# A change to a kernel

A Trainium2 kernel in raw Bass. Each change is traced through the code before it is run; then its result is given, and at the end why.

## The inputs

From the reference program:

~~~python
kernel_name = 'mk_adj_preln_d1_adj_r2_8ef8c2'
_drawn_inputs = setup_inputs
def setup_inputs(seed: int=0):
    np.random.seed(seed)
    _w = jnp.asarray
    def _rec_inputs():
        import jax
        import jax.numpy as jnp
        _gk = jax.random.key(seed)
        x = 7.22e-05 + 1 * jax.random.normal(jax.random.fold_in(_gk, 1), (32, 256, 128), jnp.float32)
        _a = jax.random.bernoulli(jax.random.fold_in(_gk, 2), 0.0078125, (32, 256, 256))
        _af = _a.astype(jnp.float32)
        adj = _af
        _nm = jnp.ones((32, 256), dtype=bool)
        nodemask = jnp.where(_nm, 1.0, 0.0).astype(jnp.float32)
        return (x, adj, nodemask)
    x, adj, nodemask = _rec_inputs()
    def _L0_gnn_setup():
        import jax, jax.numpy as jnp
        import numpy as np
        B, N, D, C, L = (64, 256, 128, 128, 5)
        EDGE_P = 0.02
        def _gru_cell(m, h, w_ih, w_hh, b_ih, b_hh):
            gi = m @ w_ih.T + b_ih
            gh = h @ w_hh.T + b_hh
            i_r, i_z, i_n = jnp.split(gi, 3, axis=-1)
            h_r, h_z, h_n = jnp.split(gh, 3, axis=-1)
            r = jax.nn.sigmoid(i_r + h_r)
            z = jax.nn.sigmoid(i_z + h_z)
            n = jnp.tanh(i_n + r * h_n)
            return (1.0 - z) * n + z * h
        key = jax.random.key(seed)
        ks = jax.random.split(key, 8)
        x = jax.random.normal(ks[0], (B, N, D), dtype=jnp.float32)
        adj = (jax.random.uniform(ks[1], (B, N, N)) < EDGE_P).astype(jnp.float32)
        mask = jnp.ones((B, N), dtype=jnp.float32)
        s = 1.0 / np.sqrt(C).astype(np.float32)
        weight = jax.random.uniform(ks[2], (L, C, C), minval=-s, maxval=s, dtype=jnp.float32)
        w_ih = jax.random.uniform(ks[3], (3 * C, C), minval=-s, maxval=s, dtype=jnp.float32)
        w_hh = jax.random.uniform(ks[4], (3 * C, C), minval=-s, maxval=s, dtype=jnp.float32)
        b_ih = jax.random.uniform(ks[5], (3 * C,), minval=-s, maxval=s, dtype=jnp.float32)
        b_hh = jax.random.uniform(ks[6], (3 * C,), minval=-s, maxval=s, dtype=jnp.float32)
        return dict(x=x, adj=adj, mask=mask, weight=weight, w_ih=w_ih, w_hh=w_hh, b_ih=b_ih, b_hh=b_hh)
    _L0_gnn_all = _L0_gnn_setup()
    _L0_gnn_in = {k: v for k, v in _L0_gnn_all.items() if k in ('weight', 'w_ih', 'w_hh', 'b_ih', 'b_hh')}
    del _L0_gnn_all
    return {'x': x, 'adj': adj, 'nodemask': nodemask, 'L0_gnn_weight': _L0_gnn_in['weight'], 'L0_gnn_w_ih': _L0_gnn_in['w_ih'], 'L0_gnn_w_hh': _L0_gnn_in['w_hh'], 'L0_gnn_b_ih': _L0_gnn_in['b_ih'], 'L0_gnn_b_hh': _L0_gnn_in['b_hh']}
def setup_inputs(seed=0):
    import zlib
    import numpy as np
    out = dict(_drawn_inputs(seed))
    spreads = {}
    factors = {}
    for name, (base, spread) in spreads.items():
        noise = np.random.default_rng([zlib.crc32(name.encode()), seed]).standard_normal(out[name].shape)
        drawn = base * np.exp(spread * noise) if base else spread * noise
        out[name] = jnp.asarray(drawn.astype(out[name].dtype))
    for name, factor in factors.items():
        out[name] = (out[name] * factor).astype(out[name].dtype)
    return out
~~~

## The kernel

This version passes the check below. Lines that stand in the diff are not repeated here, as marked.

~~~python
from contextlib import ExitStack
import concourse.bass as bass
from concourse import mybir
FP32 = mybir.dt.float32
FP16 = mybir.dt.float16
I32 = mybir.dt.int32
ALU = mybir.AluOpType
ACT = mybir.ActivationFunctionType
AX = mybir.AxisListType
B, N, D, L = 32, 256, 128, 5
G3 = 3 * D
PAIRS = B // 2
COLS = 2 * N
LOG_PAIRS = PAIRS.bit_length() - 1
CH = COLS // 128
STEPS = L * PAIRS
GP = 4
LOG_GP = GP.bit_length() - 1
GSTEPS = L * GP
GLAST = GSTEPS - GP
PREP = 4
STRETCHES = [(False, -PREP, 0)]
# ... lines 23 to 28 stand in the diff
S_AGG = S_H * S_A
S_V = 2.0 ** 14
def gnn_program(nc, x, adj, nodemask, weight, w_ih, w_hh, b_ih, b_hh, out):
    x_v = x.rearrange("(t b) (k q) d -> t q (b k) d", b=2, q=128)
    adj_v = adj.rearrange("(t b) (k q) j -> t q (b k) j", b=2, q=128)
    out_v = out.rearrange("(t b) (k q) d -> t q (b k) d", b=2, q=128)
    mask_v = nodemask.rearrange("b (k q) -> (b k) q", q=128)
    ctx = ExitStack()
    with ctx:
        def sb(name, shape, dt):
            return ctx.enter_context(nc.sbuf_tensor(name, shape, dt))
        def pb(name, shape, dt=FP32):
            return ctx.enter_context(nc.psum_tensor(name, shape, dt))
        def sem(name):
            return ctx.enter_context(nc.semaphore(name))
        xs = sb("xs", [128, PAIRS, CH, D], FP32)
        h = sb("h", [128, PAIRS, COLS], FP32)
        hT = sb("hT", [128, PAIRS, 2, COLS], FP16)
        hN = sb("hN", [128, PAIRS, 2, CH, D], FP16)
        A = sb("A", [128, PAIRS, CH, N], FP16)
        VT = sb("VT", [128, L, 2, G3], FP16)
        WT = sb("WT", [128, 2, G3], FP16)
        ident = sb("ident", [128, 128], FP32)
        ones_row = sb("ones_row", [1, 128], FP32)
        minus_half = sb("minus_half", [128, CH], FP32)
        rows = sb("rows", [70, 128], FP32)
        mask_t = sb("mask_t", [128, 2 * B], FP32)
        bias = sb("bias", [128, 6], FP32)
        bias_r = sb("bias_r", [128, 1], FP32)
        bias_z = sb("bias_z", [128, 1], FP32)
        bias_hn = sb("bias_hn", [128, 1], FP32)
        w_max = sb("w_max", [128, 3], FP32)
        warm = sb("warm", [1, 1], FP32)
        top = sb("top", [1, 8], FP32)
        scales = sb("scales", [128, 3], FP32)
        adj_in = [sb(f"adj_in{i}", [128, CH, N], FP32) for i in range(2)]
        stats = [sb(f"stats{i}", [128, CH, 6], FP32) for i in range(2)]
        moments = [sb(f"moments{i}", [128, CH, 2], FP32) for i in range(2)]
        var_s = [sb(f"var_s{i}", [128, CH], FP32) for i in range(2)]
        minus_mean = [sb(f"minus_mean{i}", [128, CH], FP32) for i in range(2)]
        rstd = [sb(f"rstd{i}", [128, CH], FP32) for i in range(2)]
        shift = [sb(f"shift{i}", [128, CH], FP32) for i in range(2)]
        h0 = [sb(f"h0{i}", [128, CH, D], FP32) for i in range(2)]
        agg = [sb(f"agg{i}", [128, 2, COLS], FP16) for i in range(2)]
        ru = [sb(f"ru{i}", [128, COLS], FP32) for i in range(2)]
        z = [sb(f"z{i}", [128, COLS], FP32) for i in range(2)]
        n = [sb(f"n{i}", [128, COLS], FP32) for i in range(2)]
        zh = [sb(f"zh{i}", [128, COLS], FP32) for i in range(2)]
        raw = h[:, GP:PAIRS, :].rearrange("p a c -> p (a c)")
        w_raw = raw[:, 0:L * D].rearrange("p (l e) -> p l e", l=L)
        ih_raw = raw[:, 640:1024].rearrange("p (g e) -> p g e", g=3)
        hh_raw = raw[:, 1024:1408].rearrange("p (g e) -> p g e", g=3)
        ihT = raw[:, 1408:1792]
        wlT = raw[:, 1792:2432].rearrange("p (l d) -> p l d", l=L)
        y = [adj_in[1][:, 2 * i:2 * i + 2, :].rearrange("p a c -> p (a c)") for i in range(2)]
        p_r = pb("p_r", [128, COLS])
        p_z = pb("p_z", [128, COLS])
        p_in = pb("p_in", [128, COLS])
        p_hn = pb("p_hn", [128, COLS])
# ... lines 88 to 93 stand in the diff
        s_adj_in = sem("adj_in_sem")
        s_out = [sem(f"out_sent{i}") for i in range(2)]
        s_pool_own = sem("pool_own")
        s_ident = sem("ident_ready")
        s_ones = sem("ones_ready")
        s_dve_own = sem("dve_own")
        s_pe_setup = sem("pe_setup")
        s_setup_used = sem("setup_used")
        s_whi = sem("weights_hi")
        s_weights = sem("weights_ready")
        s_scales = sem("scales_ready")
        s_bias = sem("bias_ready")
        s_stats_own = sem("stats_own")
        s_moments = sem("moments_ready")
        s_var = sem("var_ready")
        s_rstd = sem("rstd_ready")
        s_shift = sem("shift_ready")
        s_x0 = sem("h0_ready")
        s_h0hi = sem("h0_hi_ready")
        s_h0lo = sem("h0_lo_ready")
        s_ht0 = sem("hT0_ready")
        s_h0 = sem("h0_in_h")
        s_a = sem("a_ready")
        s_agg = sem("agg_done")
        s_agghi = sem("agg_hi_ready")
        s_agglo = sem("agg_lo_ready")
        s_pr = sem("p_r_done")
        s_pz = sem("p_z_done")
        s_pin = sem("p_in_done")
        s_r = sem("r_ready")
        s_z = sem("z_ready")
        s_t = sem("t_ready")
        s_u = sem("u_ready")
        s_n = sem("n_ready")
        s_v = sem("v_own")
        s_zh = sem("zh_ready")
        s_hnew = sem("h_new_ready")
        s_hi = sem("hi_ready")
        s_lo = sem("lo_ready")
        s_hn = [sem(f"hN_ready{i}") for i in range(2)]
        s_ty = sem("ty_done")
# ... lines 135 to 140 stand in the diff
            if isinstance(count, int) and count <= 0:
                return
            eng.wait_ge(s, count)
        def group(k):
            return k // GSTEPS
        def slot(s, k):
            return (s & (GP - 1)) + GP * group(k)
        def half(s):
            return s >> 1
# ... lines 150 to 156 stand in the diff
            return s - GLAST * (group(k) + 1)
        def first(k):
            return real(k) and k % GSTEPS < GP
        def prepared(s, k, stage):
            if -PREP + stage <= k < GP - PREP + stage:
                return s + PREP - stage, (k + PREP - stage) % 2
            start = GSTEPS * group(k) + GP
            if k >= 0 and start <= k < STEPS - GSTEPS and k % GP == stage:
                return ((s - start) >> LOG_GP) + GP * (group(k) + 1), 0
            return None
        def before(q):
            return q - 1 if isinstance(q, int) and q < GP else q
        def run(eng, step):
            for loop, a, b in STRETCHES:
                if loop:
                    with eng.Fori(a // GP, b // GP) as i:
                        for k in range(GP):
                            step(i * GP + k, a + k)
                else:
                    for s in range(a, b):
                        step(s, s)
        @block.sync
        def _(sp):
            def pair_of(q):
                return nc.s_assert_within(q, 0, PAIRS - 1, skip_runtime_bounds_check_because="the loops end there")
            def slot_of(s, k):
                if isinstance(s, int):
                    return slot(s, k)
                return pair_of(s - (s >> LOG_GP) * GP + GP * group(k))
            def to_nodes(pair):
                return sp.dma_start_transpose(hN[:, pair, :, :, :].rearrange("p t c d -> p (t c) d"),
                                              hT[:, pair, :, :].rearrange("p t c -> p (t c)"))
            def to_features(pair):
                return sp.dma_start_transpose(hT[:, pair, :, :].rearrange("p t (c q) -> p (t c) q", c=CH),
                                              hN[:, pair, :, :, :].rearrange("p t c d -> p (t c d)"))
            def load_adj(q, w):
                wait(sp, s_adj_in, 16 * q)
                wait(sp, s_a, before(q))
                sp.dma_start(adj_in[w][:, :, :], adj_v[pair_of(q)]).then_inc(s_adj_in, 16)
            def load_x(q):
                wait(sp, s_x_in[1], 16 * (q - 2))
                sp.dma_start(xs[:, pair_of(q), :, :], x_v[pair_of(q)]).then_inc(s_x_in[1], 16)
            def first_parts(s, k):
                if p := prepared(s, k, 2):
                    q, _ = p
                    wait(sp, s_h0lo, q + 1)
                    wait(sp, s_ht0, 16 * q)
                    to_features(pair_of(q)).then_inc(s_ht0, 16)
            def step(s, k):
                if k >= 0 and (p := prepared(s, k, 0)):
                    load_adj(*p)
                    if GP <= k < STEPS - GSTEPS - GP:
                        load_x(p[0] + 1)
                first_parts(s, k)
                if split(k - 1):
                    o, w = s - 1, (k - 1) % 2
                    wait(sp, s_lo, o + 1)
                    wait(sp, s_hn[w], 16 * half(o))
                    to_nodes(slot_of(o, k - 1)).then_inc(s_hn[w], 16)
                if -PREP + 1 < k < 0 and (p := prepared(s, k, 0)):
# ... lines 217 to 228 stand in the diff
            load_adj(0, 0)
            sp.wait_ge(s_x_in[1], 16)
            sp.dma_start(xs[:, 2:GP, :, :].rearrange("q t c d -> q (t c) d"),
                         x_v[2:GP].rearrange("t q c d -> q (t c) d")).then_inc(s_x_in[1], 16)
            load_adj(1, 1)
            run(sp, step)
            for w in range(2):
                sp.wait_ge(s_out[w], 16 * (PAIRS // 2))
        @block.tensor
        def _(pe):
            def setup(k):
                if k == -PREP:
                    pe.wait_ge(s_ident, 1)
                    pe.wait_ge(s_w_in[0], 16)
                    for g in range(3):
                        t = nc.tensor.transpose(p_r[:, g * D:(g + 1) * D], ih_raw[:, g, :], ident[:, :])
                    t.then_inc(s_pe_setup, 1)
                    pe.wait_ge(s_w_in[2], 16)
                    for l in range(L):
                        bank = p_z if l < 4 else p_in
                        c = (l % 4) * D
                        t = nc.tensor.transpose(bank[:, c:c + D], w_raw[:, l, :], ident[:, :])
                    t.then_inc(s_pe_setup, 1)
                    pe.wait_ge(s_w_in[1], 16)
                    for g in range(3):
                        nc.tensor.transpose(p_hn[:, g * D:(g + 1) * D], hh_raw[:, g, :], ident[:, :])
                if k == -PREP + 1:
                    pe.wait_ge(s_dve_own, OWN_MAX)
                    for i in range(3):
# ... lines 258 to 265 stand in the diff
                    nc.tensor.matmul(p_s[:, 384:387], ones_row[0:1, :], top[0:1, 0:3], start=True, stop=True
# ... lines 267 to 280 stand in the diff
                    return
                a, w = s + 1, (k + 1) % 2
                pair = slot(a, k + 1)
                if first(k + 1):
                    wait(pe, s_h0lo, pair + 1)
                    wait(pe, s_a, pair + 1)
                    if k + 1 == 1:
                        pe.wait_ge(s_weights, 1)
                else:
                    wait(pe, s_hn[w], 16 * (half(a - GP) + 1))
                wait(pe, s_agglo, a - 1)
                for b in range(2):
                    for m in range(4):
                        hf, part = m // 2, m % 2
                        t = nc.tensor.matmul(p_agg[w][:, b * N:(b + 1) * N], hN[:, pair, part, 2 * b + hf, :],
                                             A[:, pair, 2 * b + hf, :], start=(m == 0), stop=(m == 3))
                t.then_inc(s_agg, 1)
# ... lines 298 to 312 stand in the diff
                    hi, lo = hT[:, pair, 0, :], hT[:, pair, 1, :]
                    ahi, alo = agg[k % 2][:, 0, :], agg[k % 2][:, 1, :]
                    def products(bank, gate, table, data, start, stop):
                        c = gate * D
                        nc.tensor.matmul(bank[:, :], table[:, 0, c:c + D], data[0], start=start, stop=False)
                        nc.tensor.matmul(bank[:, :], table[:, 0, c:c + D], data[1], start=False, stop=False)
                        return nc.tensor.matmul(bank[:, :], table[:, 1, c:c + D], data[0], start=False, stop=stop)
                    V = VT[:, layer, :, :]
                    if k == 0:
                        pe.wait_ge(s_weights, 1)
                    if k == GP:
                        pe.wait_ge(s_weights, L)
                    if first(k):
                        wait(pe, s_ht0, 16 * (pair + 1))
                    wait(pe, s_t, s)
                    products(p_hn, 2, WT, (hi, lo), True, True)
                    wait(pe, s_r, s)
                    products(p_r, 0, WT, (hi, lo), True, False)
# ... lines 331 to 336 stand in the diff
                    setup(k)
                    if k == 0:
                        pe.wait_ge(s_weights, 2)
                    wait(pe, s_u, s)
                    products(p_in, 2, V, (ahi, alo), True, True).then_inc(s_pin, 1)
# ... lines 342 to 347 stand in the diff
                    act.dma_start(hh_raw, w_hh.rearrange("(g f) e -> f g e", g=3)).then_inc(s_w_in[1], 16)
                    act.wait_ge(s_ones, 1)
                    nc.scalar.activation(warm[:, :], ones_row[0:1, 0:1], ACT.Sigmoid)
# ... lines 351 to 372 stand in the diff
                    if part == 0:
                        wait(act, s_shift, q + 1)
                        wait(act, s_h0lo, before(q))
                    for c in range(2 * part, 2 * part + 2):
                        t = nc.scalar.activation(h0[w][:, c, :], xs[:, q, c, :], ACT.Relu,
                                                 bias=shift[w][:, c:c + 1], scale=rstd[w][:, c:c + 1])
                    if part == 1:
                        t.then_inc(s_x0, 1)
            def step(s, k):
                if k < 0:
                    setup(k)
                if real(k - 1):
                    o = s - 1
                    wait(act, s_u, o + 1)
                    nc.scalar.activation(n[(k - 1) % 2][:, :], ru[(k - 1) % 2][:, :], ACT.Tanh,
                                         bias=bias[:, 2:3], scale=scales[:, 2:3]).then_inc(s_n, 1)
                if p := prepared(s, k, 2):
                    q, w = p
                    wait(act, s_x0, q + 1)
# ... lines 392 to 397 stand in the diff
                    nc.scalar.activation(ru[k % 2][:, :], p_r[:, :], ACT.Sigmoid, bias=bias_r[:, :],
                                         scale=scales[:, 2:3]).then_inc(s_r, 1)
                if real(k + 1):
                    a, w = s + 1, (k + 1) % 2
                    wait(act, s_agg, a + 1)
# ... lines 403 to 411 stand in the diff
                    wait(act, s_hnew, o + 1)
                    nc.scalar.activation(hT[:, pair, 0, :], h[:, pair, :], ACT.Copy).then_inc(s_hi, 1)
                if real(k):
                    wait(act, s_pz, s + 1)
                    wait(act, s_hnew, s - 1)
                    nc.scalar.activation(z[k % 2][:, :], p_z[:, :], ACT.Sigmoid, bias=bias_z[:, :],
                                         scale=scales[:, 2:3]).then_inc(s_z, 1)
                if k >= 0:
# ... lines 420 to 425 stand in the diff
            own = [0]
            def chained(ins):
                own[0] += 1
                ins.then_inc(s_dve_own, 1)
                dve.wait_ge(s_dve_own, own[0])
            def setup(k):
                if k == -PREP:
                    dve.wait_ge(s_w_in[0], 16)
                    nc.vector.tensor_reduce(w_max[:, 0:1], ih_raw, AX.XY, ALU.max, apply_absolute_value=True)
                    dve.wait_ge(s_w_in[2], 16)
                    nc.vector.tensor_reduce(w_max[:, 1:2], w_raw, AX.XY, ALU.max, apply_absolute_value=True)
                    dve.wait_ge(s_w_in[1], 16)
                    chained(nc.vector.tensor_reduce(w_max[:, 2:3], hh_raw, AX.XY, ALU.max, apply_absolute_value=True))
                    assert own[0] == OWN_MAX
                if k == -PREP + 1:
                    dve.wait_ge(s_pe_setup, 3)
                    chained(nc.vector.tensor_reduce(top[:, 4:7], p_s[0:1, 0:384].rearrange("p (i c) -> p i c", i=3),
                                                    AX.X, ALU.max))
                    chained(nc.vector.tensor_scalar(top[:, 4:5], top[:, 4:5], float(D), top[:, 5:6],
                                                    ALU.mult, ALU.mult))
                    chained(nc.vector.tensor_tensor(top[:, 3:4], top[:, 4:5], top[:, 6:7], ALU.max))
                    chained(nc.vector.tensor_scalar(top[:, 3:4].bitcast(I32), top[:, 3:4].bitcast(I32), 0x7F800000,
                                                    None, ALU.bitwise_and))
                    chained(nc.vector.tensor_scalar(top[:, 3:4], top[:, 3:4], 2.0 ** -60, 2.0 ** 100,
                                                    ALU.max, ALU.min))
                    chained(nc.vector.reciprocal(top[:, 7:8], top[:, 3:4]))
                    nc.vector.tensor_scalar(top[:, 2:3], top[:, 3:4], 1.0 / (S_V * S_AGG), None, ALU.mult)
# ... lines 453 to 473 stand in the diff
                    o, w = s - 3, (k - 3) % 2
                    e = end_count(o, k - 3)
                    wait(dve, s_hn[w], 16 * (half(o) + 1))
                    wait(dve, s_out[w], 16 * half(e))
# ... lines 478 to 498 stand in the diff
                    for c in range(CH):
                        t = nc.vector.bn_aggr(moments[w][:, c, :], stats[w][:, c, :])
                    t.then_inc(s_moments, 1)
                    wait(dve, s_moments, q + 1)
                    wait(dve, s_shift, before(q))
                    nc.vector.tensor_scalar(var_s[w][:, :], moments[w][:, :, 1], EPS, 1.0 / S_H ** 2,
                                            ALU.add, ALU.mult)
                    nc.vector.tensor_scalar(minus_mean[w][:, :], moments[w][:, :, 0], -1.0, None, ALU.mult
                                            ).then_inc(s_var, 1)
            def adjacency_tile(s, k):
                if p := prepared(s, k, 1 if k < GP else 2):
                    q, w = p
                    wait(dve, s_adj_in, 16 * (q + 1))
                    nc.vector.tensor_scalar(A[:, q, :, :], adj_in[w][:, :, :], 0.0, S_A,
                                            ALU.not_equal, ALU.mult).then_inc(s_a, 1)
            def step(s, k):
                if real(k - 1):
                    o, w = s - 1, (k - 1) % 2
# ... lines 517 to 528 stand in the diff
                        dve.wait_ge(s_x_in[0], 16)
                    else:
                        wait(dve, s_x_in[1], 16 * min(q, 2) if k <= 0 else 16 * (q - 1))
                    for c in range(CH):
# ... lines 533 to 538 stand in the diff
                    setup(k)
                result_parts(s, k)
                if real(k - 1):
                    o, w = s - 1, (k - 1) % 2
                    wait(dve, s_n, o + 1)
                    nc.vector.scalar_tensor_tensor(n[w][:, :], z[w][:, :], 1.0, n[w][:, :],
                                                   ALU.subtract, ALU.mult).then_inc(s_v, 1)
                if k >= 0:
                    moments_of(s, k)
                masked(s, k)
                if k <= 0:
                    setup(k)
# ... lines 551 to 557 stand in the diff
                    wait(dve, s_v, o + 1)
# ... lines 559 to 564 stand in the diff
                                                   ALU.add, ALU.mult).then_inc(s_t, 1)
                if real(k + 1):
                    a, w = s + 1, (k + 1) % 2
                    wait(dve, s_agghi, a + 1)
                    nc.vector.tensor_tensor(agg[w][:, 1, :], p_agg[w][:, :], agg[w][:, 0, :], ALU.subtract
                                            ).then_inc(s_agglo, 1)
                if k >= 0:
                    adjacency_tile(s, k)
                if p := prepared(s, k, 3):
                    q, _ = p
                    wait(dve, s_ht0, 16 * (q + 1))
                    nc.vector.tensor_tensor(h[:, q, :], hT[:, q, 0, :], hT[:, q, 1, :], ALU.add).then_inc(s_h0, 1)
            nc.vector.memset(ones_row[:, :], 1.0).then_inc(s_ones, 1)
            run(dve, step)
        @block.gpsimd
        def _(pool):
            nc.gpsimd.memset(minus_half[:, :], -0.5)
            nc.gpsimd.memset(ident[:, :], 0.0).then_inc(s_pool_own, 1)
            pool.wait_ge(s_pool_own, 1)
            nc.gpsimd.affine_select(out=ident[:, :], in_=ident[:, :], compare_op=ALU.not_equal, fill=1.0, base=0,
                                    pattern=[[-1, 128]], channel_multiplier=1).then_inc(s_ident, 1)
            def step(s, k):
                if p := prepared(s, k, 2):
                    q, w = p
                    wait(pool, s_h0hi, q + 1)
                    nc.gpsimd.tensor_tensor(hN[:, q, 1, :, :], h0[w][:, :, :], hN[:, q, 0, :, :], ALU.subtract
                                            ).then_inc(s_h0lo, 1)
                if p := prepared(s, k, 0):
                    q, w = p
                    wait(pool, s_var, q + 1)
                    wait(pool, s_x0, before(q))
                    nc.gpsimd.tensor_tensor(rstd[w][:, :], var_s[w][:, :], minus_half[:, :], ALU.pow
                                            ).then_inc(s_rstd, 1)
# ... lines 598 to 604 stand in the diff
                                            ALU.add).then_inc(s_y, 1)
                if split(k - 1):
                    o = s - 1
                    pair = slot(o, k - 1)
                    wait(pool, s_hi, o + 1)
                    nc.gpsimd.tensor_tensor(hT[:, pair, 1, :], h[:, pair, :], hT[:, pair, 0, :], ALU.subtract
                                            ).then_inc(s_lo, 1)
                if real(k):
                    if first(k):
                        wait(pool, s_h0, slot(s, k) + 1)
                    wait(pool, s_z, s + 1)
                    wait(pool, s_hnew, s - 1)
                    nc.gpsimd.tensor_tensor(zh[k % 2][:, :], z[k % 2][:, :], h[:, slot(s, k), :], ALU.mult
                                            ).then_inc(s_zh, 1)
            run(pool, step)
_INS = ["x", "adj", "nodemask", "L0_gnn_weight", "L0_gnn_w_ih", "L0_gnn_w_hh", "L0_gnn_b_ih", "L0_gnn_b_hh"]
def kernel(**inputs):
    import numpy as _np
    import concourse.bacc as _bacc
    from concourse import mybir as _mybir
    from concourse.bass_utils import run_bass_kernel_spmd as _run
    nc = _bacc.Bacc("TRN2", target_bir_lowering=False, num_devices=1)
    arrays, args = {}, []
    for name in _INS:
        a = _np.ascontiguousarray(inputs[name])
        arrays[f"in_{name}"] = a
        args.append(nc.dram_tensor(f"in_{name}", a.shape, _mybir.dt.from_np(a.dtype), kind="ExternalInput").ap())
    args.append(nc.dram_tensor("out_0", (B, N, D), FP32, kind="ExternalOutput").ap())
    gnn_program(nc, *args)
    return _run(nc, [arrays], core_ids=[0]).results[0]["out_0"]
~~~

## The check

Each version is built for the chip and then run in the instruction-level simulator with its race detector on. The run must end, and the outputs must be finite and agree with the reference within bounds. A version can fail by a data race, a semaphore race, a deadlock, NaN or inf, wrong values, a read of memory that it has not written, or a refusal by the build. The simulator fills memory that was never written with NaN and refuses most reads of bytes that still belong to an earlier tile.

## Change 1, to the kernel above

~~~diff
--- before.py
+++ after.py
@@ -23,6 +23,7 @@
 for _g in range(0, STEPS, GSTEPS):
     STRETCHES += [(False, _g, _g + GP), (True, _g + GP, _g + GLAST), (False, _g + GLAST, _g + GSTEPS)]
 STRETCHES += [(False, STEPS, STEPS + 3)]
+DIRECT = 2
 EPS = 1e-5
 S_H = 256.0
 S_A = 1.0 / 16.0
@@ -88,6 +89,7 @@
         p_agg = [pb(f"p_agg{i}", [128, COLS]) for i in range(2)]
         p_y = pb("p_y", [128, COLS])
         p_s = pb("p_s", [128, COLS])
+        p_v = [p_agg[1][:, 0:G3], p_in[:, 0:G3], p_y[:, 0:G3], p_s[:, COLS - G3:COLS], p_y[:, 0:G3]]
         s_small_in = sem("small_in")
         s_w_in = [sem(f"w_in{i}") for i in range(3)]
         s_x_in = [sem(f"x_in{i}") for i in range(2)]
@@ -135,6 +137,7 @@
         s_ysum = sem("y_summed")
         s_ym = sem("y_masked")
         s_y = sem("y_ready")
+        s_yd = sem("y_direct_ready")
         block = ctx.enter_context(nc.Block())
         OWN_MAX, OWN_TOP = 1, 8
         def wait(eng, s, count):
@@ -150,7 +153,9 @@
         def real(k):
             return 0 <= k < STEPS
         def split(k):
-            return real(k) and k < STEPS - 1
+            return real(k) and k < STEPS - DIRECT
+        def direct(k):
+            return STEPS - DIRECT <= k < STEPS
         def end(k):
             return real(k) and k % GSTEPS >= GLAST
         def end_count(s, k):
@@ -217,12 +222,16 @@
                     load_adj(*p)
                 if k == 0:
                     load_x(GP)
-                if end(k - 3):
+                if end(k - 3) and split(k - 3):
                     o, w = s - 3, (k - 3) % 2
                     e = end_count(o, k - 3)
                     wait(sp, s_y, e + 1)
                     sp.dma_start(out_v[slot_of(o, k - 3)], y[w].rearrange("p (c d) -> p c d", c=CH)
                                  ).then_inc(s_out[w], 16)
+                if direct(k - 2):
+                    o, w = k - 2, k % 2
+                    wait(sp, s_yd, o - (STEPS - DIRECT) + 1)
+                    sp.dma_start(out_v[slot(o, o)], y[w].rearrange("p (c d) -> p c d", c=CH)).then_inc(s_out[w], 16)
             sp.dma_start(xs[:, 0, :, :], x_v[0]).then_inc(s_x_in[0], 16)
             sp.dma_start(w_raw, weight.rearrange("l d e -> d l e")).then_inc(s_w_in[2], 16)
             sp.dma_start(xs[:, 1, :, :], x_v[1]).then_inc(s_x_in[1], 16)
@@ -258,8 +267,8 @@
                         t = nc.tensor.transpose(p_s[0:1, i * 128:(i + 1) * 128], w_max[:, i:i + 1], ident[:, :])
                     t.then_inc(s_pe_setup, 1)
                     pe.wait_ge(s_setup_used, 1)
-                    for l, bank in ((0, p_agg[1]), (1, p_in)):
-                        nc.tensor.matmul(bank[:, 0:G3], wlT[:, l, :], ihT[:, :], start=True, stop=True
+                    for l in range(3):
+                        nc.tensor.matmul(p_v[l], wlT[:, l, :], ihT[:, :], start=True, stop=True
                                          ).then_inc(s_pe_setup, 1)
                     pe.wait_ge(s_ones, 1)
                     pe.wait_ge(s_dve_own, OWN_TOP)
@@ -267,14 +276,11 @@
                                      ).then_inc(s_pe_setup, 1)
                 if k == -PREP + 2:
                     pe.wait_ge(s_small_in, 48)
-                    pe.wait_ge(s_scales, 1)
-                    nc.tensor.transpose(p_s[:, 0:70], rows[:, :], ident[0:70, 0:70]
+                    nc.tensor.transpose(p_z[:, 0:70], rows[:, :], ident[0:70, 0:70]
                                         ).then_inc(s_pe_setup, 1)
-                if 0 <= k < L - 2:
-                    l = k + 2
-                    wait(pe, s_weights, l)
-                    wait(pe, s_bias, 1)
-                    nc.tensor.matmul(p_s[:, 0:G3], wlT[:, l, :], ihT[:, :], start=True, stop=True
+                if k == 2:
+                    pe.wait_ge(s_weights, 3)
+                    nc.tensor.matmul(p_v[4], wlT[:, 4, :], ihT[:, :], start=True, stop=True
                                      ).then_inc(s_pe_setup, 1)
             def aggregate(s, k):
                 if not real(k + 1):
@@ -298,15 +304,20 @@
             def step(s, k):
                 if k < 0:
                     setup(k)
-                if k == STEPS + 1:
-                    o = STEPS - 1
+                if direct(k - 2):
+                    o = k - 2
                     wait(pe, s_hnew, o + 1)
+                    wait(pe, s_yd, o - (STEPS - DIRECT))
                     for c in range(CH):
                         t = nc.tensor.transpose(p_y[:, c * 128:(c + 1) * 128],
                                                 h[:, slot(o, o), c * 128:(c + 1) * 128], ident[:, :])
                     t.then_inc(s_ty, 1)
                 if k < 0:
                     aggregate(s, k)
+                if k == -1:
+                    pe.wait_ge(s_scales, 1)
+                    nc.tensor.matmul(p_v[3], wlT[:, 3, :], ihT[:, :], start=True, stop=True
+                                     ).then_inc(s_pe_setup, 1)
                 if real(k):
                     layer = (s - GSTEPS * group(k)) >> LOG_GP
                     pair = slot(s, k)
@@ -331,6 +342,8 @@
                     wait(pe, s_agglo, s + 1)
                     products(p_r, 0, V, (ahi, alo), False, True).then_inc(s_pr, 1)
                     aggregate(s, k)
+                    if k == 0:
+                        pe.wait_ge(s_bias, 1)
                     wait(pe, s_z, s)
                     products(p_z, 1, WT, (hi, lo), True, False)
                     products(p_z, 1, V, (ahi, alo), False, True).then_inc(s_pz, 1)
@@ -342,6 +355,9 @@
             run(pe, step)
         @block.scalar
         def _(act):
+            def hi_part(l, product):
+                act.wait_ge(s_pe_setup, product)
+                nc.scalar.activation(VT[:, l, 0, :], p_v[l], ACT.Copy, scale=scales[:, 0:1]).then_inc(s_whi, 1)
             def setup(k):
                 if k == -PREP:
                     act.dma_start(ih_raw, w_ih.rearrange("(g f) e -> f g e", g=3)).then_inc(s_w_in[0], 16)
@@ -351,22 +367,12 @@
                     act.dma_start(rows[0:64, :], mask_v).then_inc(s_small_in, 16)
                     act.dma_start(rows[64:67, :], b_ih.rearrange("(g f) -> g f", g=3)).then_inc(s_small_in, 16)
                     act.dma_start(rows[67:70, :], b_hh.rearrange("(g f) -> g f", g=3)).then_inc(s_small_in, 16)
-                    act.wait_ge(s_pe_setup, 1)
-                    nc.scalar.activation(ihT[:, :], p_r[:, 0:G3], ACT.Copy)
-                    act.wait_ge(s_pe_setup, 2)
-                    nc.scalar.activation(wlT[:, 0:4, :].rearrange("p l d -> p (l d)"), p_z[:, :], ACT.Copy)
-                    nc.scalar.activation(wlT[:, 4, :], p_in[:, 0:D], ACT.Copy).then_inc(s_setup_used, 1)
-                if k == -PREP + 3:
+                if k == -PREP + 2:
                     act.wait_ge(s_scales, 1)
                     nc.scalar.activation(WT[:, 0, :], p_hn[:, 0:G3], ACT.Copy, scale=scales[:, 1:2])
-                    act.wait_ge(s_pe_setup, 4)
-                    nc.scalar.activation(VT[:, 0, 0, :], p_agg[1][:, 0:G3], ACT.Copy, scale=scales[:, 0:1]
-                                         ).then_inc(s_whi, 1)
-                if 0 <= k < L - 2:
-                    l = k + 2
-                    act.wait_ge(s_pe_setup, 6 + l)
-                    nc.scalar.activation(VT[:, l, 0, :], p_s[:, 0:G3], ACT.Copy, scale=scales[:, 0:1]
-                                         ).then_inc(s_whi, 1)
+                    hi_part(0, 4)
+                if k == 2:
+                    hi_part(4, 10)
             def first_state(s, k, part):
                 if p := prepared(s, k, 0 if part == 0 and k >= GP else 1):
                     q, w = p
@@ -392,6 +398,8 @@
                     nc.scalar.activation(hN[:, q, 0, :, :], h0[w][:, :, :], ACT.Copy).then_inc(s_h0hi, 1)
                 if real(k):
                     if k == 0:
+                        hi_part(2, 6)
+                        hi_part(3, 9)
                         act.wait_ge(s_bias, 1)
                     wait(act, s_pr, s + 1)
                     wait(act, s_n, s - 1)
@@ -403,9 +411,7 @@
                     wait(act, s_pin, a - 1)
                     nc.scalar.activation(agg[w][:, 0, :], p_agg[w][:, :], ACT.Copy).then_inc(s_agghi, 1)
                 if k == -PREP + 3:
-                    act.wait_ge(s_pe_setup, 5)
-                    nc.scalar.activation(VT[:, 1, 0, :], p_in[:, 0:G3], ACT.Copy, scale=scales[:, 0:1]
-                                         ).then_inc(s_whi, 1)
+                    hi_part(1, 5)
                 if split(k - 1):
                     o = s - 1
                     pair = slot(o, k - 1)
@@ -420,6 +426,12 @@
                     setup(k)
                 first_state(s, k, 0)
                 first_state(s, k, 1)
+                if k == -PREP + 1:
+                    act.wait_ge(s_pe_setup, 1)
+                    nc.scalar.activation(ihT[:, :], p_r[:, 0:G3], ACT.Copy)
+                    act.wait_ge(s_pe_setup, 2)
+                    nc.scalar.activation(wlT[:, 0:4, :].rearrange("p l d -> p (l d)"), p_z[:, :], ACT.Copy)
+                    nc.scalar.activation(wlT[:, 4, :], p_in[:, 0:D], ACT.Copy).then_inc(s_setup_used, 1)
             run(act, step)
         @block.vector
         def _(dve):
@@ -453,21 +465,22 @@
                     nc.vector.tensor_scalar(top[:, 1:2], top[:, 7:8], S_V * S_AGG / S_H, None, ALU.mult)
                     chained(nc.vector.tensor_scalar(top[:, 0:1], top[:, 7:8], S_V, None, ALU.mult))
                     assert own[0] == OWN_TOP
-                if k == 0:
-                    dve.wait_ge(s_whi, 2)
-                    nc.vector.scalar_tensor_tensor(VT[:, 1, 1, :], p_in[:, 0:G3], scales[:, 0:1], VT[:, 1, 0, :],
-                                                   ALU.mult, ALU.subtract).then_inc(s_weights, 1)
-                    dve.wait_ge(s_pe_setup, 7)
-                    nc.vector.tensor_scalar(mask_t[:, :], p_s[:, 0:64], 1.0 / S_H, None, ALU.mult)
-                    chained(nc.vector.tensor_copy(bias[:, :], p_s[:, 64:70]))
+                if k == -1:
+                    dve.wait_ge(s_pe_setup, 8)
+                    nc.vector.tensor_scalar(mask_t[:, :], p_z[:, 0:64], 1.0 / S_H, None, ALU.mult)
+                    chained(nc.vector.tensor_copy(bias[:, :], p_z[:, 64:70]))
                     nc.vector.tensor_tensor(bias_r[:, :], bias[:, 0:1], bias[:, 3:4], ALU.add)
                     nc.vector.tensor_tensor(bias_z[:, :], bias[:, 1:2], bias[:, 4:5], ALU.add)
                     nc.vector.tensor_scalar(bias_hn[:, :], bias[:, 5:6], scales[:, 0:1], S_AGG, ALU.mult, ALU.mult
                                             ).then_inc(s_bias, 1)
+                if k == 0:
+                    dve.wait_ge(s_whi, 2)
+                    nc.vector.scalar_tensor_tensor(VT[:, 1, 1, :], p_v[1], scales[:, 0:1], VT[:, 1, 0, :],
+                                                   ALU.mult, ALU.subtract).then_inc(s_weights, 1)
                 if 1 <= k < L - 1:
                     l = k + 1
                     dve.wait_ge(s_whi, 1 + l)
-                    nc.vector.scalar_tensor_tensor(VT[:, l, 1, :], p_s[:, 0:G3], scales[:, 0:1], VT[:, l, 0, :],
+                    nc.vector.scalar_tensor_tensor(VT[:, l, 1, :], p_v[l], scales[:, 0:1], VT[:, l, 0, :],
                                                    ALU.mult, ALU.subtract).then_inc(s_weights, 1)
             def result_parts(s, k):
                 if end(k - 3) and split(k - 3):
@@ -478,21 +491,24 @@
                     parts = hN[:, slot(o, k - 3), :, :, :].rearrange("p t c d -> p t (c d)")
                     nc.vector.tensor_tensor(y[w], parts[:, 0, :], parts[:, 1, :], ALU.add).then_inc(s_ysum, 1)
             def masked(s, k):
-                if not end(k - 3):
-                    return
-                o, w = s - 3, (k - 3) % 2
-                e = end_count(o, k - 3)
-                if split(k - 3):
-                    result = y[w]
-                    wait(dve, s_ysum, e + 1)
-                else:
-                    result = p_y[:, :]
-                    wait(dve, s_ty, 1)
-                    wait(dve, s_out[w], 16 * half(e))
-                nc.vector.tensor_tensor(y[w].rearrange("p (c d) -> p c d", c=CH),
-                                        result.rearrange("p (c d) -> p c d", c=CH),
-                                        mask_t[:, bass.ds(slot(o, k - 3) * CH, CH)].unsqueeze(2)
-                                        .to_broadcast([128, CH, D]), ALU.mult).then_inc(s_ym, 1)
+                if end(k - 3) and split(k - 3):
+                    o, w = s - 3, (k - 3) % 2
+                    wait(dve, s_ysum, end_count(o, k - 3) + 1)
+                    y_chunks = y[w].rearrange("p (c d) -> p c d", c=CH)
+                    nc.vector.tensor_tensor(y_chunks, y_chunks,
+                                            mask_t[:, bass.ds(slot(o, k - 3) * CH, CH)].unsqueeze(2)
+                                            .to_broadcast([128, CH, D]), ALU.mult).then_inc(s_ym, 1)
+            def direct_result(k):
+                if direct(k - 2):
+                    o, w = k - 2, k % 2
+                    pair = slot(o, o)
+                    wait(dve, s_ty, o - (STEPS - DIRECT) + 1)
+                    wait(dve, s_out[w], 16 * half(end_count(o, o)))
+                    for c in range(CH):
+                        m = pair * CH + c
+                        t = nc.vector.scalar_tensor_tensor(y[w][:, c * D:(c + 1) * D], p_y[:, c * D:(c + 1) * D],
+                                                           mask_t[:, m:m + 1], xs[:, pair, c, :], ALU.mult, ALU.add)
+                    t.then_inc(s_yd, 1)
             def moments_of(s, k):
                 if p := prepared(s, k, 0):
                     q, w = p
@@ -517,12 +533,6 @@
                     wait(dve, s_pin, o + 1)
                     wait(dve, s_t, o + 1)
                     nc.vector.tensor_tensor(ru[w][:, :], ru[w][:, :], p_in[:, :], ALU.add).then_inc(s_u, 1)
-                if k == -PREP + 3:
-                    dve.wait_ge(s_whi, 1)
-                    nc.vector.scalar_tensor_tensor(WT[:, 1, :], p_hn[:, 0:G3], scales[:, 1:2], WT[:, 0, :],
-                                                   ALU.mult, ALU.subtract)
-                    nc.vector.scalar_tensor_tensor(VT[:, 0, 1, :], p_agg[1][:, 0:G3], scales[:, 0:1], VT[:, 0, 0, :],
-                                                   ALU.mult, ALU.subtract).then_inc(s_weights, 1)
                 if p := prepared(s, k, 0):
                     q, w = p
                     if k == -PREP:
@@ -533,6 +543,12 @@
                         t = nc.vector.bn_stats(stats[w][:, c, :], xs[:, q, c, :])
                     t.then_inc(s_stats_own, 1)
                     wait(dve, s_stats_own, q + 1)
+                if k == -PREP + 2:
+                    dve.wait_ge(s_whi, 1)
+                    nc.vector.scalar_tensor_tensor(WT[:, 1, :], p_hn[:, 0:G3], scales[:, 1:2], WT[:, 0, :],
+                                                   ALU.mult, ALU.subtract)
+                    nc.vector.scalar_tensor_tensor(VT[:, 0, 1, :], p_v[0], scales[:, 0:1], VT[:, 0, 0, :],
+                                                   ALU.mult, ALU.subtract).then_inc(s_weights, 1)
                 if k < 0:
                     moments_of(s, k)
                 if k > 0:
@@ -551,7 +567,7 @@
                 if k < 0:
                     adjacency_tile(s, k)
                 if k == -PREP + 1:
-                    dve.wait_ge(s_pe_setup, 6)
+                    dve.wait_ge(s_pe_setup, 7)
                     nc.vector.tensor_copy(scales[:, :], p_s[:, 384:387]).then_inc(s_scales, 1)
                 if real(k - 1):
                     o, w = s - 1, (k - 1) % 2
@@ -559,6 +575,7 @@
                     wait(dve, s_zh, o + 1)
                     nc.vector.scalar_tensor_tensor(h[:, slot(o, k - 1), :], n[w][:, :], -S_H, zh[w][:, :],
                                                    ALU.mult, ALU.add).then_inc(s_hnew, 1)
+                direct_result(k)
                 if real(k):
                     wait(dve, s_r, s + 1)
                     nc.vector.scalar_tensor_tensor(ru[k % 2][:, :], p_hn[:, :], bias_hn[:, :], ru[k % 2][:, :],
@@ -598,7 +615,7 @@
                     wait(pool, s_rstd, q + 1)
                     nc.gpsimd.tensor_tensor(shift[w][:, :], minus_mean[w][:, :], rstd[w][:, :], ALU.mult
                                             ).then_inc(s_shift, 1)
-                if end(k - 3):
+                if end(k - 3) and split(k - 3):
                     o, w = s - 3, (k - 3) % 2
                     wait(pool, s_ym, end_count(o, k - 3) + 1)
                     nc.gpsimd.tensor_tensor(y[w], y[w], xs[:, slot(o, k - 3), :, :].rearrange("p c d -> p (c d)"),
~~~

### Trace

1. The hunks, in order.
- `DIRECT = 2`, and `p_v`: weight products for layers 0 to 4 sit in p_agg[1], p_in, p_y, p_s columns 128:512, and p_y again.
- New semaphore `s_yd`. `split` now stops at 78; `direct` covers 78 and 79.
- SP: the old output path is limited to split states, and a direct output waits on `s_yd`.
- PE setup: three products at k=-3, mask and bias rows into p_z, product 3 at k=-1, product 4 at k=2, direct transposes at k=80 and 81, `s_bias` wait before p_z at k=0.
- ScalarE: `hi_part`; WT and layer 0 move to k=-2; layers 2 and 3 at k=0, layer 4 at k=2; the ihT and wlT copies move to the end of k=-3.
- VectorE: bias moves to k=-1, WT and VT[0] low parts to k=-2, scales wait becomes 7, `direct_result` is added.
- Pool: the final add is limited to split states.

2. Constants: PAIRS=16, STEPS=80, GP=4, GSTEPS=20, GLAST=16. `s_pe_setup` counts on PE: ih 1, w 2, w_max 3, products 0 to 2 give 4, 5, 6, scales 7, rows 8, product 3 gives 9, product 4 gives 10. The waits: ScalarE 1 and 2, `hi_part(0, 4)`, `hi_part(1, 5)`, `hi_part(2, 6)`, `hi_part(3, 9)`, `hi_part(4, 10)`, VectorE 3, 7 and 8. Every number names its producer. All increments come from one engine, whose matmuls the Trainium skill (TensorE page) says complete in program order.

3. Can k=-3 deadlock now that the ScalarE copies come last? ScalarE first does `first_state` for q=0, waiting for `s_shift` 1. That needs VectorE's statistics at k=-4 and Pool's k=-4 work, neither of which needs PE. Then ScalarE waits for `s_pe_setup` 1 and 2, which PE gives at k=-4 after DMAs. It increments `s_setup_used`. Meanwhile PE gives 3 from `OWN_MAX`, waits for `s_setup_used`, gives 4 to 6, and waits for `OWN_TOP`. VectorE reaches own count 8 from wait 3 alone. PE gives 7, and VectorE copies scales. No cycle.

4. At k=-2 ScalarE waits for `s_scales`, writes WT high and VT[0] high, and `s_whi` is 1. VectorE, after its bn_stats for q=2, waits for `s_whi` 1 and writes both low parts; `s_weights` is 1. The hh transposes carry no increment, but they precede product 7 on PE, and scales follows 7, so p_hn is written before ScalarE reads it.

5. Is p_z free for the rows at k=-2? Its earlier content, the transposed weights, is read by the wlT copy, and PE passed `pe.wait_ge(s_setup_used, 1)` at k=-3. `small_in` 48 comes from three DMAs issued at k=-4. VectorE reads p_z at k=-1 after 8. The next PE write to p_z is at k=0, behind `pe.wait_ge(s_bias, 1)`; the `s_bias` increment is on the last bias instruction, after both p_z reads. After the wlT copy, ScalarE reads p_z only after `s_pz`. This also rules out a bank collision.
The bias_hn input `scales` was written by VectorE itself: `s_whi` 1, already passed, follows ScalarE's wait on `s_scales`. The `bias` read is behind `chained`.

6. p_s: does product 3, columns 128:512, destroy the scale row at 384:387 or the w_max data? The w_max read ends before `OWN_TOP`, and `pe.wait_ge(s_scales, 1)` covers the scale copy. ScalarE reads at k=0 after 9. VectorE reads it at k=2 with l=3, waiting for `s_whi` 4, which is layer 3's high part. The two readers are ordered.

7. p_y serves layers 2 and 4. Product 2 is written at k=-3, read by ScalarE at k=0 (`s_whi` 3), then by VectorE at k=1 (l=2, wait 3), giving `s_weights` 3. PE at k=2 waits for 3 before product 4. ScalarE reads after 10 at the end of k=2, `s_whi` 5; VectorE at k=3, l=4, waits for 5. `s_weights` reaches 5, and PE's k=GP wait for L is met.
Could that order hang? Product 4 follows p_z at k=2, which needs `s_z` 2 from ScalarE's step 1. ScalarE's step 2 z precedes its wait for 10. VectorE step 1 needs only ScalarE's step 0. No cycle.

8. p_agg[1] and p_in. `aggregate` at k=-1 has a=0 and writes p_agg[0]. At k=0 it writes p_agg[1], behind `pe.wait_ge(s_weights, 1)`, after VT[0]'s low part. p_in is first used by products behind `pe.wait_ge(s_weights, 2)`, after VT[1]'s low part at VectorE k=0. ScalarE's `s_whi` 2 at k=-1 comes after `s_agg` 1, which PE supplies before product 3.

9. ihT and wlT lie in h pairs 6 to 8. Their last reader is product 4. The earliest write to h[4] and up is the stage 3 preparation at k=7, on VectorE, after it waited for `s_whi` 5, which follows 10. Closed.

10. The tail. States 76 and 77 keep the old path, at k=79 and 80. For 78: slot is (78&3)+12=14; end_count is 78-64=14; w=0. PE at k=80 waits for `s_hnew` 79, which VectorE gives in step 79, and transposes h[14] to p_y, `s_ty` 1. VectorE at k=80 waits for `s_ty` 1 and `s_out[0]` at 112. Prior outputs with w=0 are e=0,2,...,12: seven, 112. The e=12 store is issued by SP at k=79. The four operations write y[0] and the last increments `s_yd`.
For 79: pair 15, w=1. PE waits for `s_hnew` 80 and `s_yd` 1, so p_y has been read. VectorE waits for `s_ty` 2 and `s_out[1]` 112; e=13 (state 77) is stored by SP at k=80 before SP's wait on `s_yd` 1. SP totals are 8 per parity, 128, matching the closing wait. No hang.

11. Does anyone need a split of state 78? `aggregate` for state 79 waits on `s_hn` for 75, half 37 plus 1. `result_parts` requires `split`. The removed high part carried a ScalarE wait on `s_hnew` 79. Is it missed? At k=80 ScalarE writes n[1], last used for state 77, needing 78; the z step at k=79 waits for 78. Pool's zh waits carry their own `s_hnew`. Not missed.

12. Values and legality of the new operation: in0 is PSUM p_y, in1 is SBUF xs, scalar a [128,1] SBUF column; a single PSUM tensor input, which the Trainium skill's PSUM page allows. mask_t holds the mask over S_H, and h is scaled by S_H, so mask·h + x equals the other path's mask then Pool add. Column `pair * CH + c` matches the broadcast slice. xs[14] and xs[15] were loaded and waited for by bn_stats. y[0] and y[1] are disjoint halves of adj_in[1], unused by loads after preparation as `prepared` gives w=0 for k≥GP.

13. Loops: `direct` and the k==2 setup use the static k; the Fori stretches have k from 4 to 7, 24 to 27, and so on, so neither fires there.

14. Nothing found fails. The riskiest new access is the reuse of p_y for product 4 over product 2, closed by `pe.wait_ge(s_weights, 3)`; next is y[w] in `direct_result`, closed by the `s_out` wait at 112. The forecast is a pass, with some doubt left for the setup ordering.

Verdict before the run: it passes the check (chance of passing: 91 in 100).

### Result

The version passed the check.

## Why change 1 passed

A near version failed with a data race:

~~~text
PsumBankConflict: PSUM bank conflict (core 0): DVE READ(p_s) and the earlier PE WRITE(p_s) both use PSUM bank 7, partitions 0-31, and nothing orders them: the earlier instruction is PE instruction #28 and engine DVE is only synchronized with PE instructions through #27.
Prior Instruction I-855 :  PE Matmult wait:S[scales_ready]>=1 out=[dt.float32@p_s_set+128:[[512, 128], [1, 384]]] in=[dt.float32@h_set+3456:[[8192, 128], [1, 384]], dt.float32@h_set+4224:[[8192, 128], [1, 128]]] start_tensor_calc=True stop_tensor_calc=True tile_size=(128, 128) tile_position=(0, 0)  update:S[pe_setup]++1
[cut]
~~~

From that version to this one:

~~~diff
--- before.py
+++ after.py
@@ -277,6 +277,5 @@
                 if k == -PREP + 2:
                     pe.wait_ge(s_small_in, 48)
-                    pe.wait_ge(s_scales, 1)
-                    nc.tensor.transpose(p_s[:, 0:70], rows[:, :], ident[0:70, 0:70]
+                    nc.tensor.transpose(p_z[:, 0:70], rows[:, :], ident[0:70, 0:70]
                                         ).then_inc(s_pe_setup, 1)
                 if k == 2:
@@ -344,4 +343,6 @@
                     products(p_r, 0, V, (ahi, alo), False, True).then_inc(s_pr, 1)
                     aggregate(s, k)
+                    if k == 0:
+                        pe.wait_ge(s_bias, 1)
                     wait(pe, s_z, s)
                     products(p_z, 1, WT, (hi, lo), True, False)
@@ -465,15 +466,16 @@
                     chained(nc.vector.tensor_scalar(top[:, 0:1], top[:, 7:8], S_V, None, ALU.mult))
                     assert own[0] == OWN_TOP
+                if k == -1:
+                    dve.wait_ge(s_pe_setup, 8)
+                    nc.vector.tensor_scalar(mask_t[:, :], p_z[:, 0:64], 1.0 / S_H, None, ALU.mult)
+                    chained(nc.vector.tensor_copy(bias[:, :], p_z[:, 64:70]))
+                    nc.vector.tensor_tensor(bias_r[:, :], bias[:, 0:1], bias[:, 3:4], ALU.add)
+                    nc.vector.tensor_tensor(bias_z[:, :], bias[:, 1:2], bias[:, 4:5], ALU.add)
+                    nc.vector.tensor_scalar(bias_hn[:, :], bias[:, 5:6], scales[:, 0:1], S_AGG, ALU.mult, ALU.mult
+                                            ).then_inc(s_bias, 1)
                 if k == 0:
                     dve.wait_ge(s_whi, 2)
                     nc.vector.scalar_tensor_tensor(VT[:, 1, 1, :], p_v[1], scales[:, 0:1], VT[:, 1, 0, :],
                                                    ALU.mult, ALU.subtract).then_inc(s_weights, 1)
-                    dve.wait_ge(s_pe_setup, 8)
-                    nc.vector.tensor_scalar(mask_t[:, :], p_s[:, 0:64], 1.0 / S_H, None, ALU.mult)
-                    chained(nc.vector.tensor_copy(bias[:, :], p_s[:, 64:70]))
-                    nc.vector.tensor_tensor(bias_r[:, :], bias[:, 0:1], bias[:, 3:4], ALU.add)
-                    nc.vector.tensor_tensor(bias_z[:, :], bias[:, 1:2], bias[:, 4:5], ALU.add)
-                    nc.vector.tensor_scalar(bias_hn[:, :], bias[:, 5:6], scales[:, 0:1], S_AGG, ALU.mult, ALU.mult
-                                            ).then_inc(s_bias, 1)
                 if 1 <= k < L - 1:
                     l = k + 1
~~~

The easiest place to break is bank p_s, where change 1 still puts layer 3's product, now earlier and in `p_s[:, COLS - G3:COLS]`, columns 128 to 511. PE writes it at k=-1 after only `pe.wait_ge(s_scales, 1)`.

That wait suffices because VectorE's earlier p_s reads end with the copy to `scales` that raises `s_scales`. Its next p_s read, for layer 3's low part, follows ScalarE's wait for setup count 9.

In the near version the rows were transposed into `p_s[:, 0:70]`, and VectorE read them at k=0 after count 8. Product 3 raises 9 and waited for no such read. The message fits: the earlier matmul has `wait:S[scales_ready]>=1` and starts at `p_s_set+128`. The DVE instruction is cut, but the code leaves only the `mask_t` and `bias` reads: VectorE's earlier p_s reads end before `s_scales`, and its later one follows count 9. Disjoint columns do not help: the message, like the PSUM skill page, judges by bank and partitions.

Here the rows go to p_z and are read at k=-1. PE's next p_z write follows `pe.wait_ge(s_bias, 1)`, which the last bias instruction, after both reads, raises. In the kernel before the change, the same `s_bias` wait stood before the later products into `p_s[:, 0:G3]`.

The trace in hindsight. The forecast was right. Steps 5 and 6 decided it: p_z is closed by the `s_bias` wait, and p_s by `s_scales` and count 9. One sentence is too wide: step 7's "VectorE step 1 needs only ScalarE's step 0" holds up to layer 2's low part in `setup(k)`, while the rest of that step waits on `s_n` and `s_r` from ScalarE's step 1. No cycle follows from it. Step 14 ranked the reuse of p_y as riskiest, while the near run puts the break in p_s; step 6 had already closed that bank, though without saying that the row reads had left it. The pass settles the remaining doubt over setup ordering in the simulator; a run on a chip is not run.

To carry over. When a PSUM product is moved earlier into a bank that also holds other results, list every reader of the whole bank in the partition quadrants it writes, disjoint columns included, and check that each one is either covered by the wait before the write or itself ordered after the write by its own waits.
